# A change to a kernel

A Trainium2 kernel in raw Bass. Each change is traced through the code before it is run; then its result is given, and at the end why.

## The inputs

The reference program's inputs, by name, type and shape:

~~~text
x: float32 [6250, 64]
src: int32 [206250]
dst: int32 [206250]
edge_attr_32: float32 [206250, 32]
L0_gnn_rel_w: float32 [64, 32]
L0_gnn_rel_b: float32 [64]
L0_gnn_c1_lin_w: float32 [64, 64]
L0_gnn_c1_lin_b: float32 [64]
L0_gnn_c1_ai_w: float32 [1, 64]
L0_gnn_c1_ai_b: float32 [1]
L0_gnn_c1_aj_w: float32 [1, 64]
L0_gnn_c1_aj_b: float32 [1]
L0_gnn_c1_ew_w: float32 [1, 64]
L0_gnn_c1_ew_b: float32 [1]
L0_gnn_c2_lin_w: float32 [64, 64]
L0_gnn_c2_lin_b: float32 [64]
L0_gnn_c2_ai_w: float32 [1, 64]
L0_gnn_c2_ai_b: float32 [1]
L0_gnn_c2_aj_w: float32 [1, 64]
L0_gnn_c2_aj_b: float32 [1]
L0_gnn_c2_ew_w: float32 [1, 64]
L0_gnn_c2_ew_b: float32 [1]
L1_gnn_W1: float32 [128, 64]
L1_gnn_b1: float32 [64]
L1_gnn_W2: float32 [64, 64]
L1_gnn_b2: float32 [64]
~~~

## The kernel

This version passes the check below. Parts that the changes do not touch are left out, as marked.

~~~python
import concourse.bass as bass
from concourse import mybir
from contextlib import ExitStack, contextmanager
F32 = mybir.dt.float32
BF16 = mybir.dt.bfloat16
I32 = mybir.dt.int32
ALU = mybir.AluOpType
ACT = mybir.ActivationFunctionType
AX = mybir.AxisListType
N = 6250
E = 206250
D = 64
R = 32
P = 128
NB = -(-N // P)
NP = NB * P
TABLE = NP + P
PAD_NODE = TABLE - 1
GT = 4
UNROLL = 4
W = -(-E // (P * GT * UNROLL)) * GT * UNROLL
EP = P * W
NG = W // GT
SLOT = 64
BT = GT * UNROLL
HB = BT // 2
NBATCH = W // BT
RING = 4
assert NBATCH % RING == 1
# ... lines 30 to 41 stand in the diff
EPS = 1e-5
assert N <= 1 << BITS and PAD_NODE < 1 << BITS
def bcast(ap, shape):
    return ap.unsqueeze(len(shape) - 1).to_broadcast(shape)
def mid(ap, shape):
    return ap.unsqueeze(1).to_broadcast(shape)
def over_groups(eng, stage):
    with eng.Fori(0, NG // UNROLL) as i:
        for u in range(UNROLL):
            stage(i * UNROLL + u, u)
def over_batches(eng, stage, first=0):
# ... lines 53 to 57 left out
def over_groups_skewed(eng, first, second, ahead=1):
# ... lines 59 to 66 left out
            first(g + ahead, (g + ahead) % UNROLL)
        second(g, g % UNROLL)
# ... lines 69 to 75 stand in the diff
        def sb(name, shape, dt, c=ctx):
            return c.enter_context(nc.sbuf_tensor(name, shape, dt))
        def pb(name, shape, dt, c):
            return c.enter_context(nc.psum_tensor(name, shape, dt))
        phases = []
        @contextmanager
        def phase():
# ... lines 83 to 89 left out
                        def _(pool):
                            for s in own:
                                pool.sem_clear(s)
        def sem(name):
            c, own = phases[-1]
            own.append(c.enter_context(nc.semaphore(name)))
            return own[-1]
        def onehot(dve, out, numbers, values, b, width):
            return dve.tensor_tensor(out, numbers[:, 0:width], mid(values[:, bass.ds(b * BT, BT)], [P, width, BT]), ALU.is_equal)
        def dram(name, shape, dt):
            return nc.dram_tensor(name, shape, dt, kind="Internal").ap()
        def lasting(name):
            return ctx.enter_context(nc.semaphore(name))
        table = dram("table", [TABLE, TW], F32)
        rows = dram("rows", [EP + 1, M], F32)
        peak_rows = dram("peak_rows", [EP + 1, D], F32)
        a_starts = dram("a_starts", [EP, 1], F32)
# ... lines 107 to 119 stand in the diff
        start_i = sb("start_i", [P, NB], I32)
        end_i = sb("end_i", [P, NB], I32)
# ... lines 122 to 126 left out
        iota = sb("iota", [P, P], F32)
        iota_t = sb("iota_t", [P, P, BT], BF16)
        lane = sb("lane", [P, 1], F32)
        ident = sb("ident", [P, P], F32)
        identb = sb("identb", [P, P], BF16)
# ... lines 132 to 137 left out
        bias = sb("bias", [P, 2], F32)
        with phase() as c:
            dst_i = sb("dst_i", [P, W], I32, c)
            tmp_i = sb("tmp_i", [P, W], I32, c)
# ... lines 142 to 150 left out
            hot_blk = sb("hot_blk", [P, 2, NB, BT], BF16, c)
            start_f = sb("start_f", [P, NB], F32, c)
            end_f = sb("end_f", [P, NB], F32, c)
            total = sb("total", [P, NB], F32, c)
            tmp1 = sb("tmp1", [P, NB], F32, c)
# ... lines 156 to 161 stand in the diff
            hist = pb("hist", [P, NB], F32, c)
            edges_in, small_in, made = sem("edges_in"), sem("small_in"), sem("made")
# ... lines 164 to 173 stand in the diff
                    sp.dma_start(x_sb[:, :, :], x.rearrange("(b p) f -> p b f", p=P)).then_inc(small_in, 16)
                    sp.dma_start(rel_aug[:, 0:R], rel_w).then_inc(small_in, 16)
                    sp.dma_start(rel_aug[:, R:R + 1], bass_col(rel_b)).then_inc(small_in, 16)
# ... lines 177 to 182 left out
                    sp.dma_start(table[NP:TABLE, :], zero[:, 0:TW]).then_inc(filled, 16)
                    sp.dma_start(a_table[NP:TABLE, :], zero[:, 0:D]).then_inc(filled, 16)
                    sp.dma_start(b_table[NP:TABLE, :], zero[:, 0:D]).then_inc(filled, 16)
                    sp.dma_start(rows[EP:EP + 1, :], zero[0:1, 0:M]).then_inc(filled, 16)
                    sp.dma_start(peak_rows[EP:EP + 1, :], neutral[0:1, 0:D]).then_inc(filled, 16)
                    wide = row_starts.rearrange("(p t) f -> p t f", p=P)
# ... lines 189 to 195 stand in the diff
                              allow_small_or_imprecise_dtypes=True).then_inc(made, 1)
                    pool.iota(lane[:, :], [[0, 1]], base=0, channel_multiplier=1,
                              allow_small_or_imprecise_dtypes=True).then_inc(made, 1)
                    pool.iota(first_end[:, :], [[0, 1]], base=0, channel_multiplier=W,
                              allow_small_or_imprecise_dtypes=True).then_inc(made, 1)
                    pool.memset(ones[:, :], 1.0).then_inc(made, 1)
                    pool.memset(neutral[:, :], -BIG).then_inc(made, 1)
                @block.vector
                def _(dve):
                    n = [0]
                    def then(ins):
                        ins.then_inc(chain, 1)
                        n[0] += 1
                        dve.wait_ge(chain, n[0])
                    dve.memset(prev_i[0:1, :], -1).then_inc(chain, 1)
                    n[0] += 1
                    then(dve.memset(zero[:, :], 0.0))
                    dve.wait_ge(made, 5)
                    dve.memset(z[0][:, :], 0.0).then_inc(zeroed, 1)
                    then(dve.tensor_scalar(ident[:, :], iota[:, :], lane[:, 0:1], None, ALU.is_equal))
# ... lines 216 to 222 stand in the diff
                    then(dve.tensor_scalar(tmp_i[:, :], dst_i[:, :], 7, None, ALU.logical_shift_right))
                    then(dve.tensor_copy(dblk[:, :], tmp_i[:, :]))
# ... lines 225 to 236 left out
                    then(dve.tensor_copy(first_end_i[:, :], first_end[:, :]))
                    then(dve.tensor_scalar(tmp_i[:, :], src_i[:, :], P - 1, None, ALU.bitwise_and))
# ... lines 239 to 251 stand in the diff
                    then(dve.tensor_tensor(bias[:, :], bias[:, :], v[:, :, R], ALU.add))
                    dve.wait_ge(proj_done, 2)
                    then(dve.tensor_copy(rel_t[:, :], small[0:R + 1, 128:128 + D]))
                    def onehots(b, r, turn):
                        dve.wait_ge(hot_used, b + 1)
                        onehot(dve, hot_lo[:, r % 2], iota_t, dlo, b, P).then_inc(hot_ready, 1)
                        onehot(dve, hot_blk[:, r % 2], iota_t, dblk, b, NB).then_inc(hot_ready, 1)
# ... lines 259 to 295 left out
        def chained(eng, semaphore):
            n = [0]
            def then(ins):
                ins.then_inc(semaphore, 1)
                n[0] += 1
                eng.wait_ge(semaphore, n[0])
            return then
# ... lines 303 to 323 left out
                    def _(act):
                        act.wait_ge(var_ready, 1)
                        act.activation(var[:, :], var[:, :], ACT.Sqrt).then_inc(std_ready, 1)
# ... lines 327 to 400 left out
                    def _(sp):
                        sp.wait_ge(scattered, 16 * NB)
                        sp.dma_start(at_start[:, :], a_starts.rearrange("(p t) f -> p (t f)", p=P)).then_inc(loaded, 16)
# ... lines 404 to 411 left out
        def split(dve, then, value, rest, parts):
            then(dve.tensor_copy(parts[:, 0], value))
            then(dve.tensor_tensor(rest, value, parts[:, 0], ALU.subtract))
# ... lines 415 to 552 stand in the diff
                    def _(dve):
                        then = chained(dve, chain)
                        then(dve.tensor_scalar(lane_max[:, :], lane_max[:, :], lane[:, 0:1], None, ALU.is_equal))
                        then(dve.scalar_tensor_tensor(lane_max[:, :], blk[:, :], 1.0, lane_max[:, :], ALU.add, ALU.mult))
                        then(dve.tensor_scalar(lead[:, :], lane_max[:, :], -1.0, None, ALU.add))
# ... lines 558 to 560 left out
        def peaks(tag, parts, peak):
            with phase() as c:
# ... lines 563 to 574 left out
                    sem(f"g_{n}{tag}") for n in ("re", "ho", "lo", "bi", "va", "gr", "be", "fo"))
                with nc.Block() as block:
# ... lines 577 to 624 left out
                    def _(pe):
                        pe.wait_ge(ready, 6)
                        def scatter(b, r, turn):
# ... lines 628 to 631 left out
                            for j in range(2):
# ... lines 633 to 636 left out
                                for h in range(HB):
                                    t, q = j * HB + h, h % 2
                                    to = gp[j][SLOT * q:SLOT * q + SLOT, h // 2]
                                    pe.matmul(to, hot_big[:, k, :, t], hot_lo[:, k, :, t], start=False, stop=False)
                                    for part in range(3):
                                        last = pe.matmul(to, hot_val[:, k, part, :, t], hot_lo[:, k, :, t], start=False,
                                                         stop=h >= HB - 2 and part == 2)
                                last.then_inc(grid, 1)
                        over_batches(pe, scatter)
                        pe.wait_ge(folded, 1)
                        pe.transpose(turned[:, 0:P], by_blk[:, :], ident[:, :]).then_inc(folded, 1)
        def lookups(tag, pair, found):
# ... lines 649 to 781 stand in the diff
                hot_val = sb(f"u_val{tag}", [P, 2, 3, NB, BT], BF16, c)
                hot_blk = [sb(f"u_blk{tag}{j}", [P, NB, BT], BF16, c) for j in range(2)]
                sums = pb(f"sums{tag}", [P, 3, NB], F32, c)
                hot_ready, lo_ready, val_ready, added, joined = (
                    sem(f"u_{n}{tag}") for n in ("ho", "lo", "va", "ad", "jo"))
# ... lines 787 to 815 left out
        def softmax_terms(tag, zk, xn):
            with phase() as c:
                parts = sb(f"parts{tag}", [P, 3, W], BF16, c)
                top = sb(f"top{tag}", [P, W], F32, c)
                peak = sb(f"peak{tag}", [P, NB], F32, c)
                pair = sb(f"pair{tag}", [P, 2, NB], F32, c)
                tmp = sb(f"a_tmp{tag}", [P, NB], F32, c)
                found = sb(f"found{tag}", [P, W, 2], F32, c)
                chain, chain2, exped, chain3, chain4, inverted, stored = (
                    sem(f"a_{n}{tag}") for n in ("c1", "c2", "ex", "c3", "c4", "in", "st"))
                with nc.Block() as block:
# ... lines 827 to 833 stand in the diff
                        split(dve, chained(dve, chain2), top[:, :], found[:, :, 0], parts[:, :, :])
# ... lines 835 to 837 left out
                    def _(dve):
                        then = chained(dve, chain3)
                        then(dve.tensor_copy(pair[:, 0], xn[:, :, D + 1]))
                        then(dve.tensor_tensor(tmp[:, :], xn[:, :, D + 1], peak[:, :], ALU.add))
                        then(dve.scalar_tensor_tensor(pair[:, 1], tmp[:, :], 0.01, tmp[:, :], ALU.mult, ALU.max))
# ... lines 843 to 853 left out
                    def _(act):
                        act.wait_ge(chain4, 3)
                        act.activation(zk[:, :], zk[:, :], ACT.Exp).then_inc(exped, 1)
# ... lines 857 to 859 left out
                    def _(dve):
                        dve.tensor_scalar(tmp[:, :], tmp[:, :], 1e-16, None, ALU.add).then_inc(inverted, 1)
                        dve.wait_ge(inverted, 1)
                        dve.reciprocal(xn[:, :, D + 2], tmp[:, :]).then_inc(inverted, 1)
                    @block.sync
                    def _(sp):
                        sp.wait_ge(inverted, 2)
                        sp.dma_start(table[0:NP, :].rearrange("(b p) f -> p b f", p=P), xn[:, :, :]).then_inc(stored, 16)
                        sp.wait_ge(stored, 16)
# ... lines 869 to 878 left out
                turned, chain, carried = (sem(f"k_{n}{tag}") for n in ("tu", "ch", "ca"))
# ... lines 880 to 1014 left out
                turned, copied, e_ready, added = (sem(f"c_{n}{tag}") for n in ("tu", "co", "e", "ad"))
# ... lines 1016 to 1060 left out
                def _(dve):
                    dve.tensor_tensor(x_sb[:, :, :], x_sb[:, :, :], h[:, :, :], ALU.add)
# ... lines 1063 to 1147 left out
            ready, a_ready, pre_ready, turned, hid_ready, m_ready, maxed = (sem(f"e_{n}") for n in ("re", "ar", "pr", "tu", "hi", "me", "ma"))
# ... lines 1149 to 1277 left out
                def _(dve):
                    then = chained(dve, chain)
                    then(dve.tensor_tensor(agg[:, :, :], agg[:, :, :], mid(b2_sb[:, :], [P, NB, D]), ALU.add))
                    then(dve.tensor_tensor(agg[:, :, :], agg[:, :, :], bcast(has[:, :], [P, NB, D]), ALU.mult))
                    dve.tensor_tensor(agg[:, :, :], agg[:, :, :], x_sb[:, :, :], ALU.add).then_inc(done, 1)
# ... lines 1283 to 1291 left out
def accumulate(pe, add_batch):
# ... lines 1293 to 1296 left out
    for b in range(NBATCH - RING, NBATCH):
        add_batch(b, b % RING, stop=b == NBATCH - 1)
# ... lines 1299 to 1305 stand in the diff
    from concourse.bass_utils import run_bass_kernel_spmd
    def edges(a, fill):
        a = np.asarray(a)
        pad = [(0, EP - E)] + [(0, 0)] * (a.ndim - 1)
        return np.ascontiguousarray(np.pad(a, pad, constant_values=fill).reshape((P, W) + a.shape[1:]))
    arrays = {k: np.ascontiguousarray(np.asarray(a)) for k, a in inputs.items()}
# ... lines 1312 to 1317 stand in the diff
    for name in ORDER:
        fed[f"in_{name}"] = arrays[name]
        args.append(nc.dram_tensor(f"in_{name}", arrays[name].shape, mybir.dt.from_np(arrays[name].dtype),
# ... lines 1321 to 1324 left out
~~~

## The check

Each version is built for the chip and then run in the instruction-level simulator with its race detector on. The run must end, and the outputs must be finite and agree with the reference within bounds. A version can fail by a data race, a semaphore race, a deadlock, NaN or inf, wrong values, a read of memory that it has not written, or a refusal by the build. The simulator fills memory that was never written with NaN and refuses most reads of bytes that still belong to an earlier tile. The race detector takes semaphore waits and drains, with what follows from them, as order. Queue order serves between TensorE's matmuls and transposes, except in the row-tile case below; on another engine it does not order a compute instruction's write after an earlier compute instruction's read, whatever the distance. It also counts as data races, when nothing orders them, two engines on one PSUM bank and 32-partition quadrant, reads included; two matmuls from different row tiles of one tiling mode into one bank and quadrant; and two Pool instructions in which different Q7 cores both read or both write the same 16 partitions, the cores being counted from each operand's start partition. A wait on an engine's compute instruction covers its earlier compute instructions. Most reads of SBUF or PSUM bytes last written under another tensor's name are refused, padding included.

## Change 1, to the kernel above

~~~diff
--- before.py
+++ after.py
@@ -30,12 +30,9 @@
 TW = D + 3
 M = D + R + 1
 BITS = 13
-DIGITS = 16
-LOW = P.bit_length() - 1
-FB = 2
-VALUE = BITS + 1
-TALL = 64
-HALF = GT // 2
+ROWS = BITS + 4
+CHUNKS = -(-W // P)
+WT = CHUNKS * P
 SIGN = 2.0 ** 50
 BIG = SIGN * SIGN
 SKIP = 1 << 29
@@ -69,7 +66,7 @@
 def gnn_kernel(nc, x, src, dst, attr, rel_w, rel_b,
                c1_w, c1_b, c1_ai_w, c1_ai_b, c1_aj_w, c1_aj_b, c1_ew_w, c1_ew_b,
                c2_w, c2_b, c2_ai_w, c2_ai_b, c2_aj_w, c2_aj_b, c2_ew_w, c2_ew_b,
-               w1, b1, w2, b2, out):
+               w1, b1, w2, b2, src_t, out):
     ctx = ExitStack()
     with ctx:
         ctx.enter_context(nc.allow_non_contiguous_dma(reason="columns of a few numbers"))
@@ -107,13 +104,16 @@
         a_table = dram("a_table", [TABLE, D], F32)
         b_table = dram("b_table", [TABLE, D], F32)
         row_starts = dram("row_starts", [EP, D], F32)
+        dig_rows = dram("dig_rows", [BITS, WT * P], BF16)
+        lo_rows = dram("lo_rows", [WT * P], BF16)
+        val_rows = dram("val_rows", [3, WT * P], BF16)
+        const_rows = dram("const_rows", [8, BT * P], BF16)
         src_i = sb("src_i", [P, W], I32)
         lo = sb("lo", [P, W], BF16)
         blk = sb("blk", [P, W], BF16)
         lead = sb("lead", [P, W], BF16)
         cont = sb("cont", [P, W], F32)
         z = [sb(f"z{k}", [P, W], F32) for k in range(2)]
-        digits = sb("digits", [P, W * DIGITS], BF16)
         x_sb = sb("x_sb", [P, NB, D], F32)
         h = sb("h", [P, NB, D], F32)
         count = sb("count", [P, NB], F32)
@@ -156,6 +156,10 @@
             tmp2 = sb("tmp2", [P, NB], F32, c)
             neutral = sb("neutral", [1, M], F32, c)
             zeros = sb("zeros", [P, W], F32, c)
+            src_ti = sb("src_ti", [P, WT], I32, c)
+            tmp_ti = sb("tmp_ti", [P, WT], I32, c)
+            dig_t = sb("dig_t", [P, 2, WT], BF16, c)
+            consts = sb("consts", [1, 5, P], BF16, c)
             goes_on = sb("goes_on", [P, W], F32, c)
             first_end = sb("first_end", [P, 1], F32, c)
             small = pb("small", [P, 512], F32, c)
@@ -164,10 +168,12 @@
             chain, hot_ready, hot_used = sem("chain"), sem("hot_ready"), sem("hot_used")
             sums_ready, sums_done = sem("sums_ready"), sem("sums_done")
             proj_done, zeroed, filled = sem("proj_done"), sem("zeroed"), sem("filled")
+            consts_ready, dig_ready, dig_out = sem("consts_ready"), sem("dig_ready"), sem("dig_out")
             with nc.Block() as block:
                 @block.sync
                 def _(sp):
                     sp.dma_start(src_i[:, :], src).then_inc(edges_in, 16)
+                    sp.dma_start(src_ti[:, :], src_t.rearrange("(p c) l -> p (c l)", p=P)).then_inc(edges_in, 16)
                     sp.dma_start(dst_i[:, :], dst).then_inc(edges_in, 16)
                     sp.dma_start(dst0_i[:, :], dst[:, 0:1]).then_inc(edges_in, 16)
                     sp.dma_start(prev_i[1:P, :], dst[0:P - 1, W - 1:W]).then_inc(edges_in, 16)
@@ -189,7 +195,16 @@
                     with sp.Fori(0, W // 8) as i:
                         sp.dma_start(wide[:, bass.ds(i * 8, 8), :],
                                      zero[:, :].rearrange("p (t f) -> p t f", f=D)).then_inc(filled, 16)
-                    sp.wait_ge(filled, 16 * (6 + W // 8))
+                    sp.wait_ge(consts_ready, 5)
+                    for row, k in enumerate((0, 1, 1, 1, 2, 3, 4, 4)):
+                        sp.dma_start(const_rows[row:row + 1, :].rearrange("a (t l) -> a t l", l=P),
+                                     consts[:, k:k + 1, :].to_broadcast([1, BT, P])).then_inc(filled, 16)
+                    for k in range(BITS + 1):
+                        sp.wait_ge(dig_ready, k + 1)
+                        to = dig_rows[k] if k < BITS else lo_rows
+                        sp.dma_start(to.rearrange("(p c) -> p c", p=P), dig_t[:, k % 2]).then_inc(dig_out, 16)
+                    sp.wait_ge(filled, 16 * (14 + W // 8))
+                    sp.wait_ge(dig_out, 16 * (BITS + 1))
                 @block.gpsimd
                 def _(pool):
                     pool.iota(iota[:, :], [[1, P]], base=0, channel_multiplier=0,
@@ -216,7 +231,7 @@
                     then(dve.tensor_copy(identb[:, :], ident[:, :]))
                     then(dve.tensor_copy(iota_t[:, :, :], bcast(iota[:, :], [P, P, BT])))
                     then(dve.tensor_scalar(below[:, :], iota[:, :], lane[:, 0:1], None, ALU.is_gt))
-                    dve.wait_ge(edges_in, 64)
+                    dve.wait_ge(edges_in, 80)
                     dve.wait_ge(small_in, 16 * 11)
                     then(dve.tensor_scalar(tmp_i[:, :], dst_i[:, :], P - 1, None, ALU.bitwise_and))
                     then(dve.tensor_copy(dlo[:, :], tmp_i[:, :]))
@@ -239,13 +254,22 @@
                     then(dve.tensor_copy(lo[:, :], tmp_i[:, :]))
                     then(dve.tensor_scalar(tmp_i[:, :], src_i[:, :], 7, None, ALU.logical_shift_right))
                     then(dve.tensor_copy(blk[:, :], tmp_i[:, :]))
-                    then(dve.memset(digits[:, :], 0.0))
-                    dig = digits[:, :].rearrange("p (t k) -> p t k", k=DIGITS)
-                    then(dve.memset(dig[:, :, BITS], SIGN))
-                    for k in range(BITS):
-                        then(dve.tensor_scalar(tmp_i[:, :], src_i[:, :], 1 << k, None, ALU.bitwise_and))
-                        then(dve.tensor_scalar(dig[:, :, k], tmp_i[:, :], 2.0 * SIGN / (1 << k), -SIGN,
-                                               ALU.mult, ALU.add))
+                    dve.memset(consts[:, 0], -float(BITS) * SIGN).then_inc(consts_ready, 1)
+                    dve.memset(consts[:, 1], 1.0).then_inc(consts_ready, 1)
+                    dve.memset(consts[:, 2], SIGN).then_inc(consts_ready, 1)
+                    dve.tensor_copy(consts[:, 3], iota[0:1, :]).then_inc(consts_ready, 1)
+                    dve.memset(consts[:, 4], 0.0).then_inc(consts_ready, 1)
+                    for k in range(BITS + 1):
+                        if k > 1:
+                            dve.wait_ge(dig_out, 16 * (k - 1))
+                        if k < BITS:
+                            then(dve.tensor_scalar(tmp_ti[:, :], src_ti[:, :], 1 << k, None, ALU.bitwise_and))
+                            dve.tensor_scalar(dig_t[:, k % 2], tmp_ti[:, :], 2.0 * SIGN / (1 << k), -SIGN,
+                                              ALU.mult, ALU.add).then_inc(dig_ready, 1)
+                        else:
+                            then(dve.tensor_scalar(tmp_ti[:, :], src_ti[:, :], P - 1, None, ALU.bitwise_and))
+                            dve.tensor_copy(dig_t[:, k % 2], tmp_ti[:, :]).then_inc(dig_ready, 1)
+                        dve.wait_ge(dig_ready, k + 1)
                     dve.wait_ge(proj_done, 2)
                     then(dve.tensor_copy(v[:, :, :], small[:, 0:2 * (R + 1)].rearrange("p (k r) -> p k r", k=2)))
                     then(dve.tensor_reduce(bias[:, :], bias_in[:, :].rearrange("p (k j) -> p k j", k=2), AX.X, ALU.add))
@@ -415,138 +439,124 @@
             then(dve.tensor_copy(parts[:, 1], rest))
             then(dve.tensor_tensor(parts[:, 2], rest, parts[:, 1], ALU.subtract))
         def onehot_rows(dve, out, values, g, width):
-            return dve.tensor_tensor(out, mid(iota[:, 0:width], [P, GT, width]),
-                                     bcast(values[:, bass.ds(g * GT, GT)], [P, GT, width]), ALU.is_equal)
-        def tile_maxima(tag, parts, dest, load=None, beside=None):
-            with phase() as c:
-                slot = sb(f"slot{tag}", [P, UNROLL, HALF, 2, TALL], BF16, c)
-                right = sb(f"right{tag}", [P, UNROLL, HALF, P], BF16, c)
-                left = sb(f"left{tag}", [P, UNROLL, HALF, P], BF16, c)
-                factor = sb(f"factor{tag}", [P, 1], F32, c)
-                column = sb(f"column{tag}", [P, 2, TALL], F32, c)
-                pick = sb(f"pick{tag}", [P, P], BF16, c)
-                picked = sb(f"mpick{tag}", [P, 2, TALL], F32, c)
-                bp = [pb(f"bp{tag}{j}", [P, 8 * P], BF16, c) for j in range(2)]
-                fp = pb(f"mfp{tag}", [P, 4 * P], F32, c)
-                mp = pb(f"mp{tag}", [P, 2, 2, 4, P], F32, c)
-                ready, cleared, slot_ready, turned, sides, pairs, topped, begun, made = (
-                    sem(f"m_{n}{tag}") for n in ("re", "cl", "sl", "tu", "si", "pa", "to", "be", "ma"))
-                dig = digits[:, :].rearrange("p (t k) -> p t k", k=DIGITS)
-                with nc.Block() as block:
-                    @block.gpsimd
-                    def _(pool):
-                        static = parts.shape[2] == 1
-                        pool.memset(slot[:, :, :, :, :], 0.0).then_inc(cleared, 1)
-                        pool.wait_ge(cleared, 1)
-                        if static:
-                            pool.tensor_copy(slot[:, :, :, :, VALUE:VALUE + 3].rearrange("p u a h k -> p (u a h) k"),
-                                             parts[:, :, 0].unsqueeze(1).to_broadcast([P, UNROLL * GT, 3])).then_inc(cleared, 1)
-                            pool.wait_ge(cleared, 2)
-                        pool.sem_inc(turned, UNROLL)
-                        def fill(g, u):
-                            pool.wait_ge(turned, g + 1)
-                            pool.sem_inc(begun, 1)
-                            if not static:
-                                pool.tensor_copy(slot[:, u, :, :, VALUE:VALUE + 3].rearrange("p a h k -> p h a k"),
-                                                 parts[:, :, bass.ds(g * GT, GT)].rearrange("p k (h a) -> p h a k", h=2))
-                            pool.tensor_copy(slot[:, u, :, :, 0:VALUE].rearrange("p a h k -> p h a k"),
-                                             dig[:, bass.ds(g * GT, GT), 0:VALUE].rearrange("p (h a) k -> p h a k", h=2)).then_inc(slot_ready, 1)
-                        over_groups(pool, fill)
+            return dve.tensor_tensor(out, mid(iota[:, 0:width], [P, BT, width]),
+                                     bcast(values[:, bass.ds(g * BT, BT)], [P, BT, width]), ALU.is_equal)
+        def value_rows(tag, parts):
+            with phase() as c:
+                turned = [pb(f"v_tu{tag}{j}", [P, 8 * P], BF16, c) for j in range(2)]
+                by_column = sb(f"v_by{tag}", [P, CHUNKS, 3, P], BF16, c)
+                rows_ready, copied, stored = (sem(f"v_{n}{tag}") for n in ("ro", "co", "st"))
+                tall = [min(P, W - k * P) for k in range(CHUNKS)]
+                with nc.Block() as block:
                     @block.tensor
                     def _(pe):
-                        pe.wait_ge(ready, 2)
-                        pe.transpose(fp[:, 0:P], column[:, :, :].rearrange("p t k -> p (t k)"), ident[:, :])
-                        pe.transpose(fp[:, P:2 * P], picked[:, :, :].rearrange("p t k -> p (t k)"), ident[:, :]).then_inc(ready, 1)
-                        pe.wait_ge(ready, 5)
-                        def turn(g, u):
-                            pe.wait_ge(sides, g + 1)
-                            pe.wait_ge(slot_ready, g + 1)
-                            pe.sem_inc(begun, 1)
-                            for a in range(HALF):
-                                last = pe.transpose(bp[u % 2][:, a * P:(a + 1) * P], slot[:, u, a].rearrange("p h k -> p (h k)"),
-                                                    identb[:, :])
-                            last.then_inc(turned, 1)
-                        def pair(g, u):
-                            pe.wait_ge(sides, g + 3)
-                            pe.wait_ge(topped, g + 1)
-                            for t in range(GT):
-                                own = slice(t // HALF * TALL, t // HALF * TALL + TALL)
-                                pe.matmul(mp[:, u % 2, t // HALF, t % HALF], left[own, u, t % HALF], right[own, u, t % HALF],
-                                          start=True, stop=False)
-                                last = pe.matmul(mp[:, u % 2, t // HALF, t % HALF], pick[own, :], right[own, u, t % HALF],
-                                                 start=False, stop=True)
-                            last.then_inc(pairs, 1)
-                        over_groups_skewed(pe, turn, pair)
+                        for k in range(CHUNKS):
+                            if k > 1:
+                                pe.wait_ge(copied, k - 1)
+                            for part in range(3):
+                                last = pe.transpose(turned[k % 2][0:tall[k], part * P:(part + 1) * P],
+                                                    parts[:, part, k * P:k * P + tall[k]], identb[:, :])
+                            last.then_inc(rows_ready, 1)
                     @block.scalar
                     def _(act):
-                        act.sem_inc(sides, 2)
-                        act.sem_inc(pairs, UNROLL)
-                        act.wait_ge(ready, 5)
-                        def copy_rows(g, u):
-                            act.wait_ge(turned, g + (UNROLL + 1))
-                            act.wait_ge(pairs, g + 1)
-                            act.activation(right[:, u].rearrange("p a j -> p (a j)"), bp[u % 2][:, 0:HALF * P], ACT.Copy)
-                            act.activation(left[:, u].rearrange("p a j -> p (a j)"), bp[u % 2][:, 0:HALF * P], ACT.Identity, scale=factor[:, 0:1]).then_inc(sides, 1)
-                        over_groups(act, copy_rows)
-                    @block.vector
-                    def _(dve):
-                        dve.sem_inc(topped, 2)
-                        then = chained(dve, made)
-                        then(dve.memset(column[:, :, :], 0.0))
-                        then(dve.memset(column[:, :, 0:BITS], 1.0))
-                        dve.memset(column[:, :, BITS:BITS + 1], -float(BITS)).then_inc(ready, 1)
-                        then(dve.memset(picked[:, :, :], 0.0))
-                        dve.memset(picked[:, :, VALUE:VALUE + 3], 1.0).then_inc(ready, 1)
-                        dve.wait_ge(ready, 3)
-                        dve.tensor_copy(factor[:, :], fp[:, 0:1]).then_inc(ready, 1)
-                        dve.tensor_copy(pick[:, :], fp[:, P:2 * P]).then_inc(ready, 1)
-                        def maxima(g, u):
-                            dve.wait_ge(pairs, g + (UNROLL + 1))
-                            dve.tensor_reduce(dest[:, bass.ds(g * GT, GT)].rearrange("p (h a) -> p h a", h=2), mp[:, u % 2, :, 0:HALF], AX.X, ALU.max).then_inc(topped, 1)
+                        for k in range(CHUNKS):
+                            act.wait_ge(rows_ready, k + 1)
+                            act.activation(by_column[0:tall[k], k].rearrange("p a l -> p (a l)"), turned[k % 2][0:tall[k], 0:3 * P],
+                                           ACT.Copy).then_inc(copied, 1)
+                    @block.sync
+                    def _(sp):
+                        whole = CHUNKS if tall[-1] == P else CHUNKS - 1
+                        wide = val_rows.rearrange("a (c p l) -> a p c l", p=P, l=P)
+                        sp.wait_ge(copied, CHUNKS)
+                        for part in range(3):
+                            if whole:
+                                sp.dma_start(wide[part, :, 0:whole, :], by_column[:, 0:whole, part]).then_inc(stored, 16)
+                            if whole < CHUNKS:
+                                sp.dma_start(wide[part, 0:tall[-1], whole, :], by_column[0:tall[-1], whole, part]).then_inc(stored, 16)
+                        sp.wait_ge(stored, 16 * 3 * ((1 if whole else 0) + (1 if whole < CHUNKS else 0)))
+        def tile_maxima(tag, dest, lanes=False, load=None, beside=None):
+            with phase() as c:
+                left = sb(f"left{tag}", [ROWS, RING, BT * P], BF16, c)
+                right = sb(f"right{tag}", [ROWS, RING, BT * P], BF16, c)
+                mp = [pb(f"mp{tag}{j}", [P, HB, P], F32, c) for j in range(4)]
+                const_in, pairs, topped = sem(f"m_co{tag}"), sem(f"m_pa{tag}"), sem(f"m_to{tag}")
+                left_in = [sem(f"m_le{tag}{r}") for r in range(RING)]
+                right_in = [sem(f"m_ri{tag}{r}") for r in range(RING)]
+                loads = 1 if lanes else 2
+                with nc.Block() as block:
+                    @block.sync
+                    def _(sp):
+                        for r in range(RING):
+                            sp.dma_start(right[BITS:BITS + 1, r], const_rows[4:5, :]).then_inc(const_in, 16)
+                            if lanes:
+                                sp.dma_start(right[BITS + 1:ROWS, r], const_rows[5:8, :]).then_inc(const_in, 16)
+                        def columns(b, r, turn):
+                            sp.wait_ge(pairs, b * 2 + 2)
+                            sp.dma_start(right[0:BITS, r], dig_rows[:, bass.ds(b * (BT * P), BT * P)]).then_inc(right_in[r], 16)
+                            if not lanes:
+                                sp.dma_start(right[BITS + 1:ROWS, r], val_rows[:, bass.ds(b * (BT * P), BT * P)]).then_inc(right_in[r], 16)
+                            if load is not None:
+                                load(sp, b, r)
+                        over_batches(sp, columns)
+                    @block.scalar
+                    def _(act):
+                        for r in range(RING):
+                            act.dma_start(left[BITS:ROWS, r], const_rows[0:4, :]).then_inc(const_in, 16)
+                        def rows_of(b, r, turn):
+                            act.wait_ge(pairs, b * 2 + 2)
+                            act.dma_start(left[0:BITS, r], dig_rows[:, bass.ds(b * (BT * P), BT * P)]).then_inc(left_in[r], 16)
+                        over_batches(act, rows_of)
+                    @block.tensor
+                    def _(pe):
+                        pe.sem_inc(pairs, 2 * RING)
+                        pe.wait_ge(const_in, 16 * RING * (4 - loads))
+                        def pair(b, r, turn):
+                            pe.wait_ge(left_in[r], 16 * turn)
+                            pe.wait_ge(right_in[r], 16 * loads * turn)
+                            for j in range(2):
+                                pe.wait_ge(topped, b * 2 + (j + 1))
+                                for t in range(HB):
+                                    own = slice((j * HB + t) * P, (j * HB + t + 1) * P)
+                                    last = pe.matmul(mp[r % 2 * 2 + j][:, t], left[:, r, own], right[:, r, own], start=True, stop=True)
+                                last.then_inc(pairs, 1)
+                        over_batches(pe, pair)
+                    @block.vector
+                    def _(dve):
+                        dve.sem_inc(topped, 4)
+                        def maxima(b, r):
+                            for j in range(2):
+                                dve.wait_ge(pairs, b * 2 + (j + 2 * RING + 1))
+                                dve.tensor_reduce(dest[:, bass.ds(b * BT + j * HB, HB)], mp[r % 2 * 2 + j][:, :, :], AX.X,
+                                                  ALU.max).then_inc(topped, 1)
                         if beside is None:
-                            over_groups(dve, maxima)
+                            over_batches(dve, lambda b, r, turn: maxima(b, r))
                         else:
                             beside(dve, maxima)
-                    if load is not None:
-                        @block.sync
-                        def _(sp):
-                            load(sp)
         def leaders():
             with phase() as c:
                 lane_max = sb("lane_max", [P, W], F32, c)
-                own = sb("own", [P, 3, 1], BF16, c)
-                begin = sem("l_be")
-                with nc.Block() as block:
-                    @block.vector
-                    def _(dve):
-                        dve.memset(own[:, :, :], 0.0).then_inc(begin, 1)
-                        dve.wait_ge(begin, 1)
-                        dve.tensor_copy(own[:, 0], lane[:, :])
-                att = sb("att", [P, UNROLL, GT, R], F32, c)
-                prod = sb("prod", [P, 2, GT, R], F32, c)
-                att_in = [sem(f"att_in{u}") for u in range(UNROLL)]
+                att = sb("att", [P, RING, BT, R], F32, c)
+                prod = sb("prod", [P, 2, BT, R], F32, c)
+                att_in = [sem(f"att_in{r}") for r in range(RING)]
                 prod_ready, terms = sem("prod_ready"), sem("terms")
-                def load(sp):
-                    with sp.Fori(0, NG // UNROLL) as i:
-                        for u in range(UNROLL):
-                            sp.wait_ge(prod_ready, i * UNROLL + (u + 1))
-                            sp.dma_start(att[:, u], attr[:, bass.ds((i * UNROLL + u) * GT, GT), :]).then_inc(att_in[u], 16)
+                def load(sp, b, r):
+                    sp.wait_ge(prod_ready, b + 1)
+                    sp.dma_start(att[:, r], attr[:, bass.ds(b * BT, BT), :]).then_inc(att_in[r], 16)
                 def edge_terms(dve, maxima):
-                    dve.sem_inc(prod_ready, UNROLL)
+                    dve.sem_inc(prod_ready, RING)
                     dve.sem_inc(terms, 2)
-                    with dve.Fori(0, NG // UNROLL) as i:
-                        for u in range(UNROLL):
-                            g = i * UNROLL + u
-                            dve.wait_ge(att_in[u], i * 16 + 16)
-                            dve.wait_ge(terms, g + 1)
-                            dve.tensor_tensor(prod[:, u % 2], att[:, u], mid(v[:, 0, 0:R], [P, GT, R]), ALU.mult)\
-                               .then_inc(prod_ready, 1)
-                            maxima(g, u)
-                            dve.wait_ge(prod_ready, g + (UNROLL + 1))
-                            dve.tensor_reduce(z[0][:, bass.ds(g * GT, GT)], prod[:, u % 2], AX.X, ALU.add).then_inc(terms, 1)
-                    dve.wait_ge(terms, NG + 2)
+                    def batch(b, r, turn):
+                        dve.wait_ge(att_in[r], turn * 16)
+                        dve.wait_ge(terms, b + 1)
+                        dve.tensor_tensor(prod[:, r % 2], att[:, r], mid(v[:, 0, 0:R], [P, BT, R]), ALU.mult)\
+                           .then_inc(prod_ready, 1)
+                        maxima(b, r)
+                        dve.wait_ge(prod_ready, b + (RING + 1))
+                        dve.tensor_reduce(z[0][:, bass.ds(b * BT, BT)], prod[:, r % 2], AX.X, ALU.add).then_inc(terms, 1)
+                    over_batches(dve, batch)
+                    dve.wait_ge(terms, NBATCH + 2)
                     dve.tensor_scalar(z[0][:, :], z[0][:, :], bias[:, 0:1], None, ALU.add)
-                tile_maxima("l", own[:, :, :], lane_max, load, edge_terms)
+                tile_maxima("l", lane_max, True, load, edge_terms)
                 chain = sem("l_ch")
                 with nc.Block() as block:
                     @block.vector
@@ -649,133 +659,68 @@
             with phase() as c:
                 pair_parts = sb(f"pp{tag}", [P, 3, 2 * NB], BF16, c)
                 rest = sb(f"pr{tag}", [P, 2 * NB], F32, c)
-                slot = sb(f"x_slot{tag}", [P, UNROLL, GT * DIGITS], BF16, c)
-                line = sb(f"x_line{tag}", [GT * DIGITS, UNROLL, P], BF16, c)
-                hot_t = sb(f"x_t{tag}", [P, UNROLL, GT, P], BF16, c)
-                hot_blk = sb(f"x_blk{tag}", [P, UNROLL, GT, NB], BF16, c)
-                picked = sb(f"picked{tag}", [P, UNROLL, GT, 2, NB], F32, c)
-                lane_digits = sb(f"x_ld{tag}", [GT * DIGITS, GT, P], BF16, c)
-                lane_i = sb(f"x_li{tag}", [P, 1], I32, c)
-                bit_i = sb(f"x_bi{tag}", [P, 1], I32, c)
-                digit_cols = sb(f"x_dc{tag}", [P, GT, GT, DIGITS], BF16, c)
-                minus = sb(f"x_mi{tag}", [P, 1], F32, c)
-                tp = [pb(f"tp{tag}{j}", [GT * DIGITS, 8 * P], BF16, c) for j in range(2)]
-                ep = [pb(f"ep{tag}{j}", [P, GT * P], F32, c) for j in range(2)]
-                fp = [pb(f"fp{tag}{j}", [P, GT, 2, NB], F32, c) for j in range(FB)]
-                lp = pb(f"lp{tag}", [GT * DIGITS, 8 * P], BF16, c)
-                chain, lanes, hot_ready, turned, lined, agreed, t_ready, found_ready, picked_ready, summed, slot_ready, begun = (
-                    sem(f"x_{n}{tag}") for n in ("ch", "la", "ho", "tu", "li", "ag", "t", "fo", "pi", "su", "sl", "bg"))
-                with nc.Block() as block:
-                    @block.vector
-                    def _(dve):
-                        then = chained(dve, chain)
-                        then(dve.memset(minus[:, :], 1.0 - LOW))
-                        then(dve.tensor_copy(lane_i[:, :], lane[:, :]))
-                        then(dve.memset(digit_cols[:, :, :, :], 0.0))
-                        for k in range(LOW):
-                            then(dve.tensor_scalar(bit_i[:, :], lane_i[:, :], 1 << k, None, ALU.bitwise_and))
-                            for t in range(GT):
-                                then(dve.tensor_scalar(digit_cols[:, t, t, k:k + 1], bit_i[:, :], 2.0 * SIGN / (1 << k), -SIGN,
-                                                       ALU.mult, ALU.add))
-                        split(dve, then, pair[:, :, :].rearrange("p k b -> p (k b)"), rest[:, :],
+                los = sb(f"x_los{tag}", [P, RING, BT * P], BF16, c)
+                hot_t = sb(f"x_t{tag}", [P, 2, BT * P], BF16, c)
+                hot_blk = sb(f"x_blk{tag}", [P, 2, BT, NB], BF16, c)
+                picked = sb(f"picked{tag}", [P, 2, HB, 2, NB], F32, c)
+                fp = [pb(f"fp{tag}{j}", [P, HB, P], F32, c) for j in range(4)]
+                chain, t_ready, hot_ready, found_ready, picked_ready, summed = (
+                    sem(f"x_{n}{tag}") for n in ("ch", "t", "ho", "fo", "pi", "su"))
+                los_in = [sem(f"x_lo{tag}{r}") for r in range(RING)]
+                with nc.Block() as block:
+                    @block.sync
+                    def _(sp):
+                        def spread(b, r, turn):
+                            sp.wait_ge(t_ready, b + 1)
+                            sp.dma_start(los[:, r], lo_rows[bass.ds(b * (BT * P), BT * P)].partition_broadcast(P)).then_inc(los_in[r], 16)
+                        over_batches(sp, spread)
+                    @block.vector
+                    def _(dve):
+                        split(dve, chained(dve, chain), pair[:, :, :].rearrange("p k b -> p (k b)"), rest[:, :],
                               pair_parts[:, :, :])
-                        dve.wait_ge(lanes, 1)
-                        dve.tensor_copy(lane_digits[:, :, :].rearrange("p t j -> p (t j)"), lp[:, 0:GT * P]).then_inc(lanes, 1)
+                        dve.sem_inc(t_ready, RING)
+                        dve.sem_inc(found_ready, 4)
+                        dve.sem_inc(picked_ready, 4)
+                        dve.sem_inc(summed, 2)
+                        def onehots(b, r, turn):
+                            k = r % 2
+                            dve.wait_ge(los_in[r], 16 * turn)
+                            dve.wait_ge(found_ready, b * 2 + 2)
+                            dve.tensor_scalar(hot_t[:, k], los[:, r], lane[:, 0:1], None, ALU.is_equal).then_inc(t_ready, 1)
+                            onehot_rows(dve, hot_blk[:, k], blk, b, NB).then_inc(hot_ready, 1)
+                        def choose(b, r):
+                            k = r % 2
+                            dve.wait_ge(hot_ready, b + 1)
+                            for j in range(2):
+                                dve.wait_ge(found_ready, b * 2 + (j + 5))
+                                dve.wait_ge(summed, b * 2 + (j + 1))
+                                dve.tensor_tensor(picked[:, j], fp[k * 2 + j][:, :, 0:2 * NB].rearrange("p t (a n) -> p t a n", a=2),
+                                                  hot_blk[:, k, j * HB:(j + 1) * HB].unsqueeze(2).to_broadcast([P, HB, 2, NB]),
+                                                  ALU.mult).then_inc(picked_ready, 1)
+                            for j in range(2):
+                                dve.wait_ge(picked_ready, b * 2 + (j + 5))
+                                dve.tensor_reduce(found[:, bass.ds(b * BT + j * HB, HB), :], picked[:, j], AX.X,
+                                                  ALU.add).then_inc(summed, 1)
+                        onehots(0, 0, 1)
+                        with dve.Fori(0, NBATCH // RING) as i:
+                            for u in range(1, RING + 1):
+                                onehots(i * RING + u, u % RING, i + (u // RING + 1))
+                                choose(i * RING + (u - 1), u - 1)
+                        choose(NBATCH - 1, 0)
                     @block.tensor
                     def _(pe):
-                        pe.wait_ge(chain, 3 + (1 + GT) * LOW)
-                        for t in range(GT):
-                            last = pe.transpose(lp[:, t * P:(t + 1) * P], digit_cols[:, t].rearrange("p a k -> p (a k)"), identb[:, :])
-                        last.then_inc(lanes, 1)
-                with nc.Block() as block:
-                    @block.vector
-                    def _(dve):
-                        dve.sem_inc(summed, UNROLL)
-                        dve.sem_inc(picked_ready, FB)
-                        def onehots(g, u):
-                            if not isinstance(g, int) or g >= UNROLL:
-                                dve.wait_ge(picked_ready, g + (FB + 1 - UNROLL))
-                            onehot_rows(dve, hot_blk[:, u], blk, g, NB).then_inc(hot_ready, 1)
-                        def select(g, u):
-                            dve.wait_ge(found_ready, g + (UNROLL + 1))
-                            dve.wait_ge(hot_ready, g + 1)
-                            dve.wait_ge(summed, g + 1)
-                            dve.tensor_tensor(picked[:, u], fp[u % FB][:, :, :, :],
-                                              hot_blk[:, u].unsqueeze(2).to_broadcast([P, GT, 2, NB]), ALU.mult).then_inc(picked_ready, 1)
-                        def total(g, u):
-                            dve.wait_ge(picked_ready, g + (FB + 1))
-                            dve.tensor_reduce(found[:, bass.ds(g * GT, GT), :], picked[:, u], AX.X, ALU.add).then_inc(summed, 1)
-                        for g in range(3):
-                            onehots(g, g)
-                        select(0, 0)
-                        with dve.Fori(0, NG // UNROLL - 1) as i:
-                            for u in range(UNROLL):
-                                onehots(i * UNROLL + (u + 3), (u + 3) % UNROLL)
-                                select(i * UNROLL + (u + 1), (u + 1) % UNROLL)
-                                total(i * UNROLL + u, u)
-                        for g in range(NG - UNROLL, NG):
-                            if g + 3 < NG:
-                                onehots(g + 3, (g + 3) % UNROLL)
-                            if g + 1 < NG:
-                                select(g + 1, (g + 1) % UNROLL)
-                            total(g, g % UNROLL)
-                    @block.gpsimd
-                    def _(pool):
-                        pool.sem_inc(turned, UNROLL)
-                        def fill(g, u):
-                            pool.wait_ge(turned, g + 1)
-                            pool.sem_inc(begun, 1)
-                            pool.tensor_copy(slot[:, u], digits[:, bass.ds(g * (GT * DIGITS), GT * DIGITS)]).then_inc(slot_ready, 1)
-                        over_groups(pool, fill)
-                    @block.tensor
-                    def _(pe):
-                        def turn(g, u):
-                            pe.wait_ge(lined, g + 1)
-                            pe.wait_ge(slot_ready, g + 1)
-                            pe.sem_inc(begun, 1)
-                            pe.transpose(tp[u % 2][:, 0:P], slot[:, u], identb[:, :]).then_inc(turned, 1)
-                        def agree(g, u):
-                            pe.wait_ge(lined, g + 3)
-                            pe.wait_ge(t_ready, g + 1)
-                            for t in range(GT):
-                                last = pe.matmul(ep[u % 2][:, t * P:(t + 1) * P], lane_digits[:, t], line[:, u], start=True, stop=True)
-                            last.then_inc(agreed, 1)
-                        def find(g, u):
-                            pe.wait_ge(t_ready, g + 3)
-                            pe.wait_ge(picked_ready, g + 1)
-                            for t in range(GT):
-                                for k in range(3):
-                                    last = pe.matmul(fp[u % FB][:, t, :, :].rearrange("p k b -> p (k b)"), hot_t[:, u, t],
-                                                     pair_parts[:, k], start=k == 0, stop=k == 2)
-                            last.then_inc(found_ready, 1)
-                        turn(0, 0)
-                        turn(1, 1)
-                        agree(0, 0)
-                        with pe.Fori(0, NG // UNROLL - 1) as i:
-                            for u in range(UNROLL):
-                                turn(i * UNROLL + (u + 2), (u + 2) % UNROLL)
-                                agree(i * UNROLL + (u + 1), (u + 1) % UNROLL)
-                                find(i * UNROLL + u, u)
-                        for g in range(NG - UNROLL, NG):
-                            if g + 2 < NG:
-                                turn(g + 2, (g + 2) % UNROLL)
-                            if g + 1 < NG:
-                                agree(g + 1, (g + 1) % UNROLL)
-                            find(g, g % UNROLL)
-                    @block.scalar
-                    def _(act):
-                        act.sem_inc(lined, 2)
-                        act.sem_inc(t_ready, 2)
-                        act.sem_inc(found_ready, UNROLL)
-                        def copy_line(g, u):
-                            act.wait_ge(turned, g + (UNROLL + 1))
-                            act.activation(line[:, u], tp[u % 2][:, 0:P], ACT.Copy).then_inc(lined, 1)
-                        def equal(g, u):
-                            act.wait_ge(agreed, g + 1)
-                            act.wait_ge(found_ready, g + 1)
-                            act.activation(hot_t[:, u].rearrange("p t j -> p (t j)"), ep[u % 2][:, :], ACT.Relu,
-                                           bias=minus[:, :], scale=1.0 / BIG).then_inc(t_ready, 1)
-                        over_groups_skewed(act, copy_line, equal)
+                        def find(b, r, turn):
+                            k = r % 2
+                            pe.wait_ge(t_ready, b + (RING + 1))
+                            for j in range(2):
+                                pe.wait_ge(picked_ready, b * 2 + (j + 1))
+                                for t in range(HB):
+                                    for part in range(3):
+                                        last = pe.matmul(fp[k * 2 + j][:, t, 0:2 * NB],
+                                                         hot_t[:, k, (j * HB + t) * P:(j * HB + t + 1) * P],
+                                                         pair_parts[:, part], start=part == 0, stop=part == 2)
+                                last.then_inc(found_ready, 1)
+                        over_batches(pe, find)
         def sums_by_src(tag, parts, total):
             with phase() as c:
                 hot_lo = sb(f"u_lo{tag}", [P, 2, P, BT], BF16, c)
@@ -827,7 +772,8 @@
                     @block.vector
                     def _(dve):
                         split(dve, chained(dve, chain), zk[:, :], top[:, :], parts[:, :, :])
-                tile_maxima(tag, parts[:, :, :], top)
+                value_rows(tag, parts)
+                tile_maxima(tag, top)
                 with nc.Block() as block:
                     @block.vector
                     def _(dve):
@@ -1299,7 +1245,7 @@
 _C = ("lin_w", "lin_b", "ai_w", "ai_b", "aj_w", "aj_b", "ew_w", "ew_b")
 ORDER = (["x", "src", "dst", "edge_attr_32", "L0_gnn_rel_w", "L0_gnn_rel_b"]
          + [f"L0_gnn_c{k}_{n}" for k in (1, 2) for n in _C]
-         + ["L1_gnn_W1", "L1_gnn_b1", "L1_gnn_W2", "L1_gnn_b2"])
+         + ["L1_gnn_W1", "L1_gnn_b1", "L1_gnn_W2", "L1_gnn_b2", "src_t"])
 def kernel(**inputs):
     import numpy as np
     import concourse.bacc as bacc
@@ -1312,6 +1258,7 @@
     arrays["x"] = np.pad(arrays["x"], [(0, NP - N), (0, 0)])
     arrays["src"] = edges(inputs["src"], PAD_NODE)
     arrays["dst"] = edges(inputs["dst"], PAD_NODE)
+    arrays["src_t"] = np.ascontiguousarray(np.pad(arrays["src"].T, [(0, WT - W), (0, 0)], constant_values=PAD_NODE))
     arrays["edge_attr_32"] = edges(inputs["edge_attr_32"], 0)
     nc = bacc.Bacc("TRN2", target_bir_lowering=False, num_devices=1)
     fed, args = {}, []
~~~

### Trace

1. The diff, in order.
   - Constants: DIGITS, LOW, FB, VALUE, TALL and HALF go; ROWS = 17, CHUNKS = 13 and WT = 1664 come in.
   - Signature, ORDER and host: `src_t`, shape [1664, 128], padded with PAD_NODE.
   - DRAM: `dig_rows`, `lo_rows`, `val_rows`, `const_rows`. SBUF `digits` goes.
   - First phase: `src_ti`, `tmp_ti`, `dig_t` (two slots), `consts`; semaphores `consts_ready`, `dig_ready`, `dig_out`; `edges_in` wait 64 to 80; `filled` wait 6 to 14 plus W // 8.
   - `onehot_rows` goes from GT to BT columns; `value_rows` is new.
   - `tile_maxima` is rewritten around DMA rings and four `mp` tensors; `leaders` now works by batches.
   - `lookups` is rewritten with `los`, two `hot_t` slots and four `fp` tensors; `softmax_terms` calls `value_rows`.

2. Sizes. W = 1616, NBATCH = 101, BT = 16, HB = 8. The first phase gains 6656 × 3 + 1280 = 21248 bytes per partition and loses the 51712 of `digits`, so SBUF does not grow there. Each `mp` or `fp` is 8 × 128 × 4 = 4096 bytes, two banks; four of them fill the eight banks exactly. No other PSUM tensor is printed in their enclosing phases. Each matmul output at fixed t has 128 or 98 fp32 columns inside one bank.

3. Is the transposed layout right? `src_t` viewed as `(p c) l -> p (c l)` has c = 13, so partition p holds flat elements p·1664 onward. `to.rearrange("(p c) -> p c", p=P)` writes them back at the same flat index t·128 + l. Batch b reads from b·2048, which is column 16b. The last read ends at 101·2048 = 206848, below 212992. Argument order matches, with `src_t` just before `out`. Five edge loads make 80.

4. Constants. Rows 0 to 7 are -13·SIGN, 1, 1, 1, SIGN, iota, 0, 0. `consts_ready` reaches 5 before the copies. `iota[0:1, :]` is read after `made` ≥ 5. The eight new `filled` DMAs account for 14 in place of 6. Left rows 13..16 face SIGN and three value rows; equal nodes give 13·2^100 - 13·2^100 + value, unequal ones a large negative. The value rows follow the cancelling rows, so summing in row order keeps the value; the Trainium skill says partial sums build up as data moves through the array. The order in which the simulator sums rows is not printed.

5. The two-slot digit loop. DVE runs `if k > 1: dve.wait_ge(dig_out, 16 * (k - 1))`, then writes `dig_t[:, k % 2]` and increments `dig_ready`. Sync waits `dig_ready` ≥ k + 1 and starts a DMA from that slot, with `.then_inc(dig_out, 16)`.
   - k = 0: slot 0 written, `dig_ready` = 1, DMA 0 issued.
   - k = 1: no `dig_out` wait; slot 1 written, `dig_ready` = 2, DMA 1 may be issued at once.
   - k = 2: DVE waits for `dig_out` ≥ 16 and rewrites slot 0, which DMA 0 reads.
   Can something other than DMA 0 supply part of that 16? Sync's only wait before DMA 1 is `dig_ready` ≥ 2, with no wait on `dig_out`. Both DMAs may therefore be in flight. The Trainium skill's DMA page states that completion is not FIFO per issuing engine, and that two DMAs in flight on one semaphore can fill a count before the earlier has landed. Eight increments from each would meet the wait while DMA 0 still reads slot 0.

6. Does another wait close it? Between DVE's second `dig_ready` increment and its k = 2 wait there is only `dve.wait_ge(dig_ready, k + 1)`, DVE's own work. At k = 7 the threshold is 96, meant for DMAs 0..5, while DMA 6 was issued on `dig_ready` ≥ 7 and can contribute. At k = 13 the threshold is 192, and DMA 12 can contribute in the same way. Only sync's final `dig_out` ≥ 224 covers all increments, and it comes after the slots were reused. The suspicion stands: a wait that different increments can meet, with a slot overwrite depending on it.

7. `value_rows`. Chunk k reuses `turned[k % 2]` after `copied` ≥ k - 1, which is ACT's copy of chunk k - 2. The last chunk is 80 rows high. Twelve whole chunks and one short one give 6 DMAs, matching 96. Columns from 1616 of `val_rows` are unwritten and unread.

8. `tile_maxima`. Const DMAs number 8, or 12 with lanes, matching 16·4·(4 - loads). Slot reuse: `pairs` ≥ 2b + 2 equals 8 + 2(b - 3), the end of batch b - 4. Each slot has its own `left_in` and `right_in`, waited in full, assuming the unseen `over_batches` passes turn = b // 4 + 1. `topped` ≥ 2b + j + 1 equals 4 + 2(b - 2) + j + 1, the reader of the same `mp`. PE and DVE touch distinct banks. In `leaders`, `prod_ready` ≥ b + 1 frees the `att` slot of b - 4, and `terms` ≥ b + 1 the `prod` slot of b - 2. At the end `terms` = 103.

9. `lookups`. At b = 2, `found_ready` ≥ 6 means 4 seeds and both halves of batch 0, so `hot_t[:, 0]` is free. `hot_blk[:, 0]` is read by DVE itself; `choose(0)` waited for `picked_ready` 6 before this write, so that read is closed. For batch 100, slot 0, turn 25 + 0: u = 4, i = 24 gives turn 24 + 2 = 26, and slot 0 has indeed had 26 loads. PE's reuse of `fp` needs `picked_ready` ≥ 2b + j + 1, the read two batches back. `onehots(b + 1)` before `choose(b)` asks of PE only find(b - 1), whose `fp` tensors were freed by `choose(b - 3)`; no cycle with PE. `picked` is guarded by `summed`.

10. Weighing. The maxima and lookup rings close, and space, layout and totals agree. The shared `dig_out` count in step 5 is not ordered by any printed line; it arises in the first phase, before the other new stages. The forecast is a semaphore race there. The doubt is whether the detector takes DMAs of one queue as completing in order, and a lesser one is the row summation order of step 4.

Verdict before the run: it fails with a semaphore race (chance of passing: 30 in 100).

### Result

The version failed with a semaphore race.

~~~text
SemaphoreRace: DVE (I-208) waits for semaphore $113 dig_out >= 16, which can be met by SP (I-99) (incremented it to 16) and also by SP (I-101) (incremented it to 32): on hardware the wait may pass after either.
~~~

## Trying a fix

Step 5 found this: the DVE wait `dig_out` >= 16 at k = 2 can be met by SP's I-99 and I-101, DMAs 0 and 1. A repair must give each `dig_t` slot its own count, which keeps both DMAs in flight; the other printed DMA rings already do so.

~~~diff
--- before.py
+++ after.py
@@ -169,5 +169,6 @@
             sums_ready, sums_done = sem("sums_ready"), sem("sums_done")
             proj_done, zeroed, filled = sem("proj_done"), sem("zeroed"), sem("filled")
-            consts_ready, dig_ready, dig_out = sem("consts_ready"), sem("dig_ready"), sem("dig_out")
+            consts_ready, dig_ready = sem("consts_ready"), sem("dig_ready")
+            dig_out = [sem(f"dig_out{k}") for k in range(2)]
             with nc.Block() as block:
                 @block.sync
@@ -203,7 +204,8 @@
                         sp.wait_ge(dig_ready, k + 1)
                         to = dig_rows[k] if k < BITS else lo_rows
-                        sp.dma_start(to.rearrange("(p c) -> p c", p=P), dig_t[:, k % 2]).then_inc(dig_out, 16)
+                        sp.dma_start(to.rearrange("(p c) -> p c", p=P), dig_t[:, k % 2]).then_inc(dig_out[k % 2], 16)
                     sp.wait_ge(filled, 16 * (14 + W // 8))
-                    sp.wait_ge(dig_out, 16 * (BITS + 1))
+                    for k in range(2):
+                        sp.wait_ge(dig_out[k], 16 * ((BITS + 2 - k) // 2))
                 @block.gpsimd
                 def _(pool):
@@ -262,5 +264,5 @@
                     for k in range(BITS + 1):
                         if k > 1:
-                            dve.wait_ge(dig_out, 16 * (k - 1))
+                            dve.wait_ge(dig_out[k % 2], 16 * (k // 2))
                         if k < BITS:
                             then(dve.tensor_scalar(tmp_ti[:, :], src_ti[:, :], 1 << k, None, ALU.bitwise_and))
~~~

Before digit k, DVE waits for 16 * (k // 2) on its slot, exactly the DMAs up to k - 2. DMA k needs `dig_ready` >= k + 1, which follows that wait, so no other increment can meet it. The final waits are 112 each for seven DMAs per slot. One more semaphore is small. The larger risk is a fault hidden until now, above all whether the single 17-row matmul keeps the small values beside the cancelling 2^100 terms. Chance of passing: 72 in 100.

The patched version passed the check.

The run confirms that splitting `dig_out` by slot removes the semaphore race, and that the 17-row matmul keeps values within the bounds in the simulator; the patched version was not run on a chip. The patch cures the fault: each reuse wait now counts only its own slot's DMAs. It costs one semaphore, keeps both DMAs in flight and undoes nothing of the change. No other printed ring needs it. The try says too much with "must": a sync wait for `dig_out` >= 16 * k before DMA k would also order the counts, but would keep only one of these DMAs in flight.

## Why change 1 failed

The rule comes from the message and from the Trainium skill's page on DMA: a wait proves the transfers that it counts done only if every other transfer that adds to the same count is ordered after the wait or after the counted increments, since completion is not FIFO per issuing engine.

Before the change these lines had no such need. The digits were written once into the SBUF tensor `digits`, behind DVE's own `chain` waits, and no DMA emptied a slot that was then rewritten. By that page a chip could be harmed too: later digits could reach `dig_rows[0]` while DMA 0 still reads (not run).

The trace in hindsight. The forecast was right. Step 5 decided it, and step 6 rightly found the same gap at 96 and 192. Step 9 has one false phrase: "turn 25 + 0" for batch 100; the call gives i + (u // RING + 1) = 24 + 2 = 26, as the same sentence then says. The message settles the doubt whether the detector takes DMAs of one queue as finishing in order: for this wait on the shared count `dig_out` it does not. The patched version keeps the row layout of step 4, so the summation order holds in the simulator; for a chip that is not run. Steps 8 and 9 rested on the left-out body of `over_batches`.

To carry over. Where a ring of buffers filled or drained by DMAs is added, check at each wait on a DMA count whether another DMA on the same semaphore may be issued before the wait has passed and before the counted DMAs have finished; if so, one count cannot tell which slot is free, even when one queue issues all of them.
